# A change to a kernel

A Trainium2 kernel in raw Bass. Each change is traced through the code before it is run; then its result is given, and at the end why.

## The inputs

From the reference program:

~~~python
kernel_name = 'mk_flamingo_gated_d1_seqx_r8_9343a5'
~~~

The reference program's inputs, by name, type and shape:

~~~text
x: float32 [8, 128, 512]
ctx_4096: float32 [8, 128, 512]
mask_BxSxS2_ff1: float32 [8, 128, 128]
g_xattn: float32 [1]
g_ffn: float32 [1]
L0_xattn_wq: float32 [512, 4096]
L0_xattn_wk: float32 [512, 1024]
L0_xattn_wv: float32 [512, 1024]
L0_xattn_wo: float32 [4096, 512]
L0_ffn_W_gate: float32 [1376, 512]
L0_ffn_W_up: float32 [1376, 512]
L0_ffn_W_down: float32 [512, 1376]
~~~

## The kernel

This version passes the check below. Parts that the changes do not touch are left out, as marked.

~~~python
from contextlib import ExitStack
import concourse.bass as bass
from concourse import mybir
P = 128
F32 = mybir.dt.float32
F32R = mybir.dt.float32r
ALU = mybir.AluOpType
ACT = mybir.ActivationFunctionType
AX_X = mybir.AxisListType.X
LN_EPS = 1e-5
MASKED = -1e9
NO_BOUND = 3e38
# ... lines 13 to 34 left out
):
    B, S, DM = x.shape
    KC = DM // P
    G = wk.shape[0]
    HPG = wo.shape[1]
    FC = w_ffn.shape[0]
    HALF = B // 2
    ROWS = HALF * S
    UNITS = G * B
    PAIRS = G // 2
    assert S == P and ROWS == 512 and DM == 512 and HPG == 4 and B == 8 and G == 8
    rope_order = [(0, 0, 0), (0, 1, 0)]
    rope_order += [(0, half, 1 + h) for half in range(2) for h in range(HPG)]
    rope_order += [(g, half, j) for g in range(1, G) for half in range(2) for j in range(1 + HPG)]
    rope_no = {unit: n for n, unit in enumerate(rope_order)}
    def rope_units(g, b):
        if g + 1 == G:
            return []
        half, h = b // HALF, b % HALF
        units = [(g + 1, half, 0)] if h == 0 else []
        return units + [(g + 1, half, 1 + h)]
    def slot_of(n):
        return (n // B, n % B) if n < UNITS else None
# ... lines 58 to 63 left out
    def first_weights(u):
# ... lines 65 to 67 left out
        if at:
            gr, br = at
            if br == 0 and gr + 1 < G:
                out += [("q", gr + 1, 3)]
            if br >= 5 and gr + 2 < G:
                out += ([("k", gr + 2, 0)] if br == 5 else []) + [("q", gr + 2, br - 5)]
        if b in (1, 2) and g % 2 == 0 and g // 2 + 1 < PAIRS:
            out += [("v", g // 2 + 1, b - 1)]
        if b in (5, 7) and g + 1 < G:
# ... lines 77 to 84 stand in the diff
    def step_weights(f):
        out = [("gate", f + 1, 0), ("up", f + 1, 0)] if f + 1 < FC else []
        out += [("first", f + AHEAD_GATE + 1, 0)] if f + AHEAD_GATE + 1 < FC else []
        return out + [("down", f + 1, 0)]
    def down_of(n):
        if n in (FC - 1, FC):
            return (1, 0) if n == FC - 1 else (0, FC - 1)
        return n // FC, n % FC
    last_weights = [("down", n, 0) for n in range(FC + 1, 2 * FC)]
    blocks = [("v", 0, 0), ("v", 0, 1), ("k", 0, 0)] + [("q", 0, h) for h in range(HPG)]
    blocks += [("o", 0, h) for h in range(HPG)] + [("k", 1, 0)] + [("q", 1, h) for h in range(HPG)]
    for u in range(UNITS):
        blocks += slot_weights(u)
    blocks += bridge_weights
    for f in range(FC):
# ... lines 100 to 105 left out
    with ExitStack() as ctx:
        def sb(name, shape, dt=F32):
            return ctx.enter_context(nc.sbuf_tensor(name, shape, dt))
        def sem(name):
            return ctx.enter_context(nc.semaphore(name))
        xn_hi = sb("xn_hi", [P, 2, KC, ROWS], F32R)
        xn_lo = sb("xn_lo", [P, 2, KC, ROWS], F32R)
# ... lines 113 to 120 left out
        wo_hi = sb("wo_hi", [P, WO_SLOTS, DM], F32R)
        wo_lo = sb("wo_lo", [P, WO_SLOTS, DM], F32R)
# ... lines 123 to 128 left out
        acc = sb("acc", [P, B, DM])
        raw = sb("raw", [P, RING, DM])
        q_rot = sb("q_rot", [P, 2, HPG, ROWS])
        k_rot = sb("k_rot", [P, 2, ROWS])
        bound = sb("bound", [P, B, S])
        tables = sb("tables", [P, 4, P])
        cos_q, sin_q, cos_k, sin_k = (tables[:, n, :] for n in range(4))
        idn = sb("idn", [P, P])
        swap = sb("swap", [P, 2, ROWS])
# ... lines 138 to 155 left out
        rows_last = q_rot[:, 0, 0:2, :]
        p_scratch = nc.dram_tensor("p_scratch", (P_SLOTS, P, HPG * P), F32, kind="Internal").ap()
        bank = [ctx.enter_context(nc.psum_tensor(f"bank{n}", [P, 512], F32)) for n in range(8)]
        ps_rope = [bank[0], bank[1]]
        ps_v_first = [bank[2], bank[7], bank[5], bank[6]]
        ps_v = bank[2]
        ps_s = [bank[3], bank[7]]
        ps_o, ps_wo = bank[5], bank[6]
# ... lines 164 to 170 stand in the diff
        flat_lo = c_lo[:, :, :, :].rearrange("p a k r -> p (a k r)")
        SIDE = 2 * DM
        SIDE_COLS = DM // 2 + 2 * DM
        STORE = SIDE + 2 * SIDE_COLS
        t23_hi = wq_hi[:, :, :].rearrange("p (t k) r -> p t k r", t=2)
        t23_lo = wq_lo[:, :, :].rearrange("p (t k) r -> p t k r", t=2)
        t4_hi, t4_lo = wo_hi[:, 2:4, :], wo_lo[:, 2:4, :]
# ... lines 178 to 181 left out
        def hidden_store(v, o, k, t, flat):
            rows = v[:, :, :].rearrange("p (n b) r -> p n (b r)", n=4)
            return ([rows[:, n, :] for n in range(4)] + [o[:, n, :] for n in (0, 1, 4, 5)]
                    + [k[:, :], t[:, :], flat[:, STORE:STORE + DM]])
        late_hi = hidden_store(v_hi, wo_hi, wk_hi, pt_hi, flat_hi)
        late_lo = hidden_store(v_lo, wo_lo, wk_lo, pt_lo, flat_lo)
        x_half = q_rot[:, 1, :, :]
        x_late = q_rot[:, 0, 2:4, :]
        t_sums = [bound[:, :, :].rearrange("p b s -> p (b s)"), swap[:, :, :].rearrange("p a r -> p (a r)")]
        s_sums = k_rot[:, :, :].rearrange("p a r -> p (a r)")
# ... lines 192 to 201 stand in the diff
        w_in = [sem(f"w_in{n}") for n in range(RING)]
        out_stored = sem("out_stored")
        w_hi_ok, w_lo_ok, w_lo_dve_ok = sem("w_hi_ok"), sem("w_lo_ok"), sem("w_lo_dve_ok")
        c_hi_ok, c_lo_ok, c_lo_dve_ok = sem("c_hi_ok"), sem("c_lo_ok"), sem("c_lo_dve_ok")
        ln_stats, ln_aggr, ln_var, ln_rstd, ln_shift, ln_rows = (
            sem(n) for n in ("ln_stats", "ln_aggr", "ln_var", "ln_rstd", "ln_shift", "ln_rows"))
        half_ok = sem("half_ok")
        xt_done, xn_hi_ok, xn_lo_ok = sem("xt_done"), sem("xn_hi_ok"), sem("xn_lo_ok")
        bound_cmp, bound_ok, tanh_ok = sem("bound_cmp"), sem("bound_ok"), sem("tanh_ok")
        rope_done, swap_ok, cos_ok, sin_ok, rot_ok = (
            sem(n) for n in ("rope_done", "swap_ok", "cos_ok", "sin_ok", "rot_ok"))
        v_done, v_hi_ok, v_lo_ok = sem("v_done"), sem("v_hi_ok"), sem("v_lo_ok")
        s_done, s_bound_ok, s_max_ok, exp_ok, rinv_ok, prob_ok = (
            sem(n) for n in ("s_done", "s_bound_ok", "s_max_ok", "exp_ok", "rinv_ok", "prob_ok"))
        turned_ok, pt_hi_ok, pt_lo_ok = sem("turned_ok"), sem("pt_hi_ok"), sem("pt_lo_ok")
        p_out = [sem(f"p_out{n}") for n in range(P_SLOTS)]
        p_in = [sem(f"p_in{n}") for n in range(P_SLOTS)]
        o_done, ot_hi_ok, ot_lo_ok = sem("o_done"), sem("ot_hi_ok"), sem("ot_lo_ok")
# ... lines 220 to 227 stand in the diff
            sem(n) for n in ("p1_ok", "u2_ok", "u3_ok", "u4_ok", "c11_ok", "c22_ok", "c21_ok", "c12_ok"))
        silu_early_ok, silu_late_ok, hid_early_ok, hid_late_ok = (
            sem(n) for n in ("silu_early_ok", "silu_late_ok", "hid_early_ok", "hid_late_ok"))
        hid_hi_ok, hid_lo_ok, late_hi_ok, late_lo_ok = (
            sem(n) for n in ("hid_hi_ok", "hid_lo_ok", "late_hi_ok", "late_lo_ok"))
        dn_done, y_done, y_ok = sem("dn_done"), sem("y_done"), sem("y_ok")
# ... lines 234 to 237 left out
        def part(t, b):
            return t[:, b // HALF, :, (b % HALF) * P:(b % HALF + 1) * P]
        def c_raw(b):
            return q_rot[:, b // HALF, b % HALF, :]
        def chunks(ap):
            return ap.rearrange("p (k r) -> p k r", k=KC)
# ... lines 244 to 251 left out
        def pt(u):
            return (wq_hi[:, 0, :], wq_lo[:, 0, :]) if u >= UNITS - B and u % 2 else (pt_hi[:, :], pt_lo[:, :])
        def rotated(unit):
            g, half, j = unit
            return k_rot[:, half, :] if j == 0 else q_rot[:, half, j - 1, :]
        def v_cols(g):
            return slice((g % 2) * P, (g % 2 + 1) * P)
        def first_at(f):
            return SIDE + SIDE_COLS + (f - 2) * DM if f in (2, 3) else f % 2 * DM
        def weight(blk, hi):
# ... lines 262 to 270 left out
            if kind == "down":
                return (wd_hi if hi else wd_lo)[:, n % 2 * DM:(n % 2 + 1) * DM]
            at = {"first": first_at(n), "up": SIDE + n % 2 * SIDE_COLS, "gate": SIDE + n % 2 * SIDE_COLS + HB}[kind]
            return (flat_hi if hi else flat_lo)[:, at:at + {"first": DM, "up": HB, "gate": 2 * DM}[kind]]
        def sum_at(f, n):
            at = SIDE + f % 2 * SIDE_COLS + n * HB
            return slice(at, at + HB)
# ... lines 278 to 283 left out
        def _(sp):
# ... lines 285 to 288 left out
            def load_w(blk):
# ... lines 290 to 301 left out
                else:
                    i = down_of(i)[1] if kind == "down" else i
                    of = w_ffn[i, {"first": 0, "gate": 0, "up": 1, "down": 2}[kind]]
# ... lines 305 to 327 left out
            for b in range(1, HALF):
                load_c(b)
            load_w(("k", 0, 0))
            for b in range(HALF):
                load_x(b)
            for b in range(HALF, B):
                load_c(b)
            sp.dma_start(tables[:, :, :], rope.rearrange("n p r -> p n r")).then_inc(tables_in, 16)
            for h in range(HPG):
                load_w(("q", 0, h))
            for b in range(HALF, B):
# ... lines 339 to 358 left out
            for u in range(UNITS):
                if u + 3 < UNITS:
                    put_probs(u + 3)
                if u + 2 < UNITS:
                    for blk in slot_weights(u + 2):
                        load_w(blk)
                if u + 3 < UNITS:
# ... lines 366 to 368 left out
            for f in range(FC):
                for blk in step_weights(f):
                    load_w(blk)
            for n, blk in enumerate(last_weights):
                load_w(blk)
                if n == 4:
                    for b in range(HALF):
                        store(b)
            for b in range(HALF, B):
# ... lines 378 to 380 left out
        def _(pe):
            def product(out_ps, lhs, rhs, first=True, last=True):
                (lh, ll), (rh, rl) = lhs, rhs
                pe.matmul(out_ps, lh, rh, start=first, stop=False)
                pe.matmul(out_ps, lh, rl, start=False, stop=False)
                return pe.matmul(out_ps, ll, rh, start=False, stop=last)
            def weights_ready(blk):
                pe.wait_ge(*weight_split(blk))
# ... lines 389 to 393 left out
            def keep_clock(products):
                for _ in range(products):
                    pe.matmul(bank[3][:, 0:P], idn[:, :], idn[:, :], start=True, stop=True)
# ... lines 397 to 400 left out
            def first_transpose_x(b):
                pe.wait_ge(ln_rows, b + 1)
                if b >= 2:
                    pe.wait_ge(xn_lo_ok, b - 1)
                transpose_x(b, rows_first, ps_x_first[b % 2]).then_inc(xt_done, 1)
# ... lines 406 to 416 stand in the diff
                if pair == 0:
                    context_ready(b)
                    weights_ready(("v", 0, 1))
                    if b >= 4:
                        pe.wait_ge(v_lo_ok, b - 3)
                    ps = ps_v_first[b % 4]
                else:
                    weights_ready(("v", pair, 1))
                    pe.wait_ge(v_lo_ok, n)
                    ps = ps_v
                for k in range(KC):
                    mm = product(ps[:, 0:2 * P], (part(c_hi, b)[:, k, :], part(c_lo, b)[:, k, :]),
                                 (wv_hi[:, k, :], wv_lo[:, k, :]), k == 0, k == KC - 1)
                mm.then_inc(v_done, 1)
            def project_rope(unit):
# ... lines 432 to 435 left out
                if j == 0:
                    weights_ready(("k", g, 0))
                    w, act = (wk_hi[:, :], wk_lo[:, :]), (c_hi, c_lo)
                else:
                    weights_ready(("q", g, j - 1))
                    w, act = (wq_hi[:, j - 1, :], wq_lo[:, j - 1, :]), (xn_hi, xn_lo)
                for k in range(KC):
                    c = slice(k * P, (k + 1) * P)
# ... lines 444 to 446 left out
            def scores(u):
                g, b = u // B, u % B
                half, r = b // HALF, slice((b % HALF) * P, (b % HALF + 1) * P)
# ... lines 450 to 452 left out
                for h in range(HPG):
                    mm = pe.matmul(ps_s[u % 2][:, h * P:(h + 1) * P], q_rot[:, half, h, r], k_rot[:, half, r],
# ... lines 455 to 464 left out
            def project_out(u):
# ... lines 466 to 468 left out
                for h in range(HPG):
                    w = ("o", u // B, h)
                    weights_ready(w)
                    c = slice(h * P, (h + 1) * P)
                    product(ps_wo[:, :], (ot_hi[:, u % 2, c], ot_lo[:, u % 2, c]), (weight(w, True), weight(w, False)),
                            h == 0, h == HPG - 1).then_inc(wo_done, 1)
            def block_product(ps, a_cols, b_of):
                for k in range(2):
                    c = slice(a_cols.start + k * P, a_cols.start + (k + 1) * P)
                    mm = product(ps[:, :], (flat_hi[:, c], flat_lo[:, c]),
                                 (b_of[0][:, k, :], b_of[1][:, k, :]), k == 0, k == 1)
                return mm
            b11 = xn_hi[:, 0, 0:2, :], xn_lo[:, 0, 0:2, :]
            b21 = xn_hi[:, 0, 2:4, :], xn_lo[:, 0, 2:4, :]
            t1 = xn_hi[:, 1, 0:2, :], xn_lo[:, 1, 0:2, :]
            b22 = xn_hi[:, 1, 2:4, :], xn_lo[:, 1, 2:4, :]
            t2 = t23_hi[:, 0, :, :], t23_lo[:, 0, :, :]
            t3 = t23_hi[:, 1, :, :], t23_lo[:, 1, :, :]
            t4 = t4_hi, t4_lo
            def p1(f):
                weights_ready(("first", f, 0))
                if f == 0:
                    pe.wait_ge(xh_lo_ok, HALF)
                if f == AHEAD_GATE - 1:
                    pe.wait_ge(acc_ok, UNITS)
# ... lines 494 to 496 left out
                block_product(ps_1[f], slice(at, at + HB), b11).then_inc(p1_done, 1)
            def p2(f):
                pe.wait_ge(p1_ok, f + 1)
                at = first_at(f) + HB
                block_product(ps_1[f], slice(at, at + HB), b21).then_inc(p2_done, 1)
# ... lines 502 to 517 stand in the diff
                else:
                    pe.wait_ge(u3_ok, f)
# ... lines 520 to 529 stand in the diff
                    pe.wait_ge(hid_lo_ok, f + 1)
                    h_hi, h_lo = hid_hi[f % 2], hid_lo[f % 2]
                else:
                    pe.wait_ge(late_lo_ok, f + 1)
                    h_hi, h_lo = late_hi[f], late_lo[f]
# ... lines 535 to 540 stand in the diff
                    mm = product(ps_y[half][r][:, :], (h_hi[:, c], h_lo[:, c]), w, f == 0, f == FC - 1)
                    if f == FC - 1:
                        mm.then_inc(y_done, 1)
                if f < FC - 1:
                    mm.then_inc(dn_done, 1)
            pe.wait_ge(ident_in, 16)
# ... lines 547 to 559 left out
            pe.wait_ge(xn_lo_ok, HALF)
# ... lines 561 to 582 left out
            for u in range(UNITS):
# ... lines 584 to 587 left out
                if u + AHEAD < UNITS:
# ... lines 589 to 593 left out
                if g == G - 1 and 3 <= b <= 6:
                    last_transpose_x(b - 3)
                if g == G - 1 and b == 7:
                    last_transpose_x(4)
            project_out(UNITS - 1)
            p1(0)
            last_transpose_x(5)
            p1(1)
            p2(0)
            last_transpose_x(6)
            p1(2)
            p2(1)
            last_transpose_x(7)
# ... lines 607 to 612 stand in the diff
                if f + AHEAD_GATE < FC:
                    p1(f + AHEAD_GATE)
                p7(f)
                if f + AHEAD_GATE < FC:
                    p2(f + AHEAD_GATE)
# ... lines 618 to 624 stand in the diff
        def _(act):
            def split_c(b):
                act.wait_ge(c_in[b], 16)
                act.activation(part(c_hi, b), chunks(c_raw(b)), ACT.Copy).then_inc(c_hi_ok, 1)
            def split_w(blk):
                n = block_no[blk]
                kind, i, m = blk
                act.wait_ge(w_in[n % RING], 16 * (n // RING + 1))
                if kind == "v" and i >= 1:
                    act.wait_ge(v_done, i * B)
                elif kind == "k" and i >= 1:
                    act.wait_ge(rope_done, rope_no[(i - 1, 1, 0)] + 1)
                elif kind == "q" and i >= 1:
                    act.wait_ge(rope_done, rope_no[(i - 1, 1, 1 + m)] + 1)
                elif kind == "o" and i * HPG + m >= WO_SLOTS:
                    before = i * HPG + m - WO_SLOTS
                    act.wait_ge(wo_done, (before // HPG * B + B - 1) * HPG + before % HPG + 1)
                elif kind == "first" and i < AHEAD_GATE or kind in ("up", "gate") and i == 0:
                    act.wait_ge(rope_done, rope_no[(G - 1, 1, 0)] + 1)
                elif kind in ("up", "gate") and i == 1:
                    act.wait_ge(p2_done, AHEAD_GATE)
                elif kind == "first":
                    act.wait_ge(p2_done, i - 3 if i < AHEAD_GATE + 2 else i - 1)
                elif kind == "up":
                    act.wait_ge(p4_done, i - 1)
                elif kind == "gate":
                    act.wait_ge(p3_done, i - 1)
                elif kind == "down" and i < 2:
                    act.wait_ge(v_done, PAIRS * B)
                elif kind == "down" and i - 2 == FC:
                    act.wait_ge(y_done, HALF)
                elif kind == "down":
                    act.wait_ge(dn_done, i - 1 if i - 2 < FC else i - 2)
                src = raw[:, n % RING, :]
                if kind == "up":
                    src = src[:, HB:DM]
                elif kind == "gate":
                    act.wait_ge(s_ok, 4 * (i + 1))
                    src = s_sums
                act.activation(weight(blk, True), src, ACT.Copy).then_inc(w_hi_ok, 1)
            def take_xn(b, total, ps):
                act.wait_ge(xt_done, total + 1)
                act.activation(part(xn_hi, b), chunks(ps[:, :]), ACT.Copy).then_inc(xn_hi_ok, 1)
            def first_row(b):
                act.wait_ge(ln_shift, b // HALF + 1)
# ... lines 670 to 681 left out
            def take_x_half(b):
                act.wait_ge(xl_done, b + 1)
                act.activation(x_half[:, b, :], ps_x_last[b][:, :], ACT.Copy).then_inc(x_raw_ok, 1)
                act.wait_ge(x_raw_ok, b + 1)
                act.activation(part(xn_hi, b), chunks(x_half[:, b, :]), ACT.Copy).then_inc(xh_hi_ok, 1)
            def take_x_late(n):
                act.wait_ge(xl_done, HALF + n + 1)
                if n >= 2:
                    act.wait_ge(xt_lo_ok, n - 1)
                act.activation(x_late[:, n % 2, :], ps_x_last[HALF + n][:, :], ACT.Copy).then_inc(x_raw_ok, 1)
            def t_high(n):
                c = slice(n * P, (n + 1) * P)
                act.wait_ge(t_ok, 4 * n + 2)
                act.activation(part(xn_hi, HALF + n), chunks(x_late[:, n % 2, :]), ACT.Copy).then_inc(xt_hi_ok, 1)
                act.wait_ge(t_ok, 4 * n + 4)
                ts = t_sums[n % 2]
                act.activation(t23_hi[:, :, :, c], ts[:, 0:DM].rearrange("p (t k r) -> p t k r", t=2, k=2),
                               ACT.Copy).then_inc(t_hi_ok, 1)
                act.activation(t4_hi[:, :, c], ts[:, DM:DM + HB].rearrange("p (k r) -> p k r", k=2),
                               ACT.Copy).then_inc(t_hi_ok, 1)
            def swap_halves(unit):
# ... lines 703 to 707 left out
                act.activation(swap[0:P // 2, n % 2, :], ps[P // 2:P, :], ACT.Copy)
                act.activation(swap[P // 2:P, n % 2, :], ps[0:P // 2, :], ACT.Copy).then_inc(swap_ok, 1)
# ... lines 710 to 728 left out
            def take_probs(u):
                act.wait_ge(p_in[u % P_SLOTS], 16 * 4 * (u // P_SLOTS + 1))
                if u >= 1:
                    act.wait_ge(o_done, u - 1 if u > UNITS - B else u)
                act.activation(pt(u)[0], pt_raw[:, u % 2, :], ACT.Copy).then_inc(pt_hi_ok, 1)
# ... lines 734 to 805 left out
            normalise(2)
            take_probs(0)
            swap_halves((1, 0, 1))
            normalise(3)
            swap_halves((1, 0, 2))
# ... lines 811 to 818 stand in the diff
                if u + AHEAD - 1 < UNITS:
                    exponentials(u + AHEAD - 1)
                for blk in later_weights(u):
                    split_w(blk)
                if u + AHEAD - 1 < UNITS - HALF:
# ... lines 824 to 828 left out
                if g == G - 1:
# ... lines 830 to 838 left out
            def take_p1(f):
                act.wait_ge(p1_done, f + 1)
                if f >= PAST:
                    act.wait_ge(c11_ok, f - PAST + 1)
                    act.wait_ge(u2_ok, f - PAST + 1)
                act.activation(p_first[f % PAST], ps_1[f][:, :], ACT.Copy).then_inc(p1_ok, 1)
# ... lines 845 to 847 left out
            def late_silu(f):
                act.wait_ge(c12_ok, f + 1)
                if f >= 1:
                    act.wait_ge(hid_late_ok, f)
                act.activation(silu_late, c12, ACT.Silu).then_inc(silu_late_ok, 1)
# ... lines 853 to 856 left out
                act.activation(hid_hi[f % 2], hid_early, ACT.Copy).then_inc(hid_hi_ok, 1)
            def late_high(f):
                act.wait_ge(hid_late_ok, f + 1)
                act.activation(late_hi[f], hid_late, ACT.Copy).then_inc(late_hi_ok, 1)
            take_x_late(0)
# ... lines 862 to 881 stand in the diff
                    late_silu(f - 1)
                if f + AHEAD_GATE < FC:
                    take_p1(f + AHEAD_GATE)
                if f >= 1:
                    late_high(f - 1)
                if f + 1 < FC:
                    split_w(("gate", f + 1, 0))
                    split_w(("up", f + 1, 0))
                if f + AHEAD_GATE < FC:
                    early_silu(f + AHEAD_GATE)
                if f + AHEAD_GATE + 1 < FC:
                    split_w(("first", f + AHEAD_GATE + 1, 0))
                early_high(f)
                split_w(("down", f + 1, 0))
            late_silu(FC - 1)
            late_high(FC - 1)
# ... lines 898 to 900 left out
        def _(dve):
            def sub(out_lo, whole, hi):
                return dve.tensor_tensor(out_lo, whole, f32(hi), ALU.subtract)
            def split_c(b):
                dve.wait_ge(c_hi_ok, b + 1)
                sub(part(c_lo, b), chunks(c_raw(b)), part(c_hi, b)).then_inc(c_lo_dve_ok, 1)
            def split_w(blk):
                n = block_no[blk]
                dve.wait_ge(w_hi_ok, n + 1)
                sub(weight(blk, False), raw[:, n % RING, :], weight(blk, True)).then_inc(w_lo_dve_ok, 1)
            def ln_stat(b, total):
                if total < B:
                    dve.wait_ge(x_in[b], 16)
                else:
                    dve.wait_ge(acc_ok, UNITS - B + b + 1)
# ... lines 916 to 919 left out
            def ln_add_eps(b0, b1, aggregated):
                dve.wait_ge(ln_aggr, aggregated)
                dve.tensor_scalar(minus_mean[:, b0:b1], meanvar[:, b0:b1, 0], -1.0, None, ALU.mult)
                dve.tensor_scalar(vareps[:, b0:b1], meanvar[:, b0:b1, 1], LN_EPS, None, ALU.add).then_inc(ln_var, 1)
            def split_xn(b, total, ps):
                dve.wait_ge(xn_hi_ok, total + 1)
                sub(part(xn_lo, b), chunks(ps[:, :]), part(xn_hi, b)).then_inc(xn_lo_ok, 1)
            def first_xn(b):
                split_xn(b, b, ps_x_first[b % 2])
            def t_parts(n):
# ... lines 930 to 941 stand in the diff
            def t_low(n):
                c = slice(n * P, (n + 1) * P)
                ts = t_sums[n % 2]
# ... lines 945 to 957 stand in the diff
                if f >= 1:
# ... lines 959 to 970 stand in the diff
                if n >= 2:
                    dve.wait_ge(rot_ok, n - 1)
                dve.tensor_tensor(heads(rope_c[:, n % 2, :]), heads(ps_rope[n % 2][:, :]),
                                  over_heads(cos_k if unit[2] == 0 else cos_q), ALU.mult).then_inc(cos_ok, 1)
            def rope_sin(unit):
                n = rope_no[unit]
                dve.tensor_tensor(heads(rope_s[:, n % 2, :]), heads(swap[:, n % 2, :]),
# ... lines 978 to 981 left out
            def split_v(pair, b):
# ... lines 983 to 985 left out
                sub(v_lo[:, b, :], ps[:, 0:2 * P], v_hi[:, b, :]).then_inc(v_lo_ok, 1)
# ... lines 987 to 1002 left out
            def split_outputs(u):
                dve.wait_ge(ot_hi_ok, u + 1)
                sub(by_quarter(ot_lo[:, u % 2, :]), quarters(ps_o[:, :]), by_quarter(ot_hi[:, u % 2, :])).then_inc(ot_lo_ok, 1)
            def add_out(u):
                dve.wait_ge(wo_done, HPG * (u + 1))
                b = u % B
                dve.scalar_tensor_tensor(out=acc[:, b, :], in0=ps_wo[:, :], scalar=gate_tanh[:, 0:1],
                                         in1=acc[:, b, :], op0=ALU.mult, op1=ALU.add).then_inc(acc_ok, 1)
# ... lines 1011 to 1022 left out
            for b in range(HALF):
                ln_moments(b, b)
            ln_add_eps(0, HALF, HALF)
# ... lines 1026 to 1040 left out
            for b in range(HALF, B):
                ln_moments(b, b)
            ln_add_eps(HALF, B, B)
# ... lines 1044 to 1079 left out
            for u in range(UNITS):
                g, b = slot_of(u)
                split_outputs(u)
                if u + AHEAD - 2 < UNITS:
                    turn_probs(u + AHEAD - 2)
                if u + AHEAD - 1 < UNITS:
                    invert_sums(u + AHEAD - 1)
                if u >= 1:
                    add_out(u - 1)
                if g == G - 1 and b >= 1:
                    ln_stat(b - 1, B + b - 1)
                if u + AHEAD < UNITS:
                    row_max(u + AHEAD)
                if g == G - 1 and b >= 1:
# ... lines 1094 to 1101 stand in the diff
                    rotate(unit)
            def early_gate(f):
                dve.wait_ge(p2_done, f + 1)
                if f >= PAST:
                    dve.wait_ge(hid_early_ok, f - PAST + 1)
                dve.tensor_tensor(silu_early[f % PAST], ps_1[f][:, :], p_first[f % PAST], ALU.add).then_inc(c11_ok, 1)
            def second_u(f):
                dve.wait_ge(p6_done, f + 1)
                if f >= 1:
                    dve.wait_ge(u3_ok, f)
                dve.tensor_tensor(u2, ps_64[:, :], p_first[f % PAST], ALU.add).then_inc(u2_ok, 1)
            def fourth_u(f):
                dve.wait_ge(u2_ok, f + 1)
# ... lines 1115 to 1121 stand in the diff
                    dve.wait_ge(c21_ok, f)
                dve.tensor_tensor(u3, ps_7[:, :], u2, ALU.add).then_inc(u3_ok, 1)
            def late_up(f):
# ... lines 1125 to 1131 stand in the diff
                    dve.wait_ge(hid_early_ok, f)
                dve.tensor_tensor(c21, ps_64[:, :], u3, ALU.add).then_inc(c21_ok, 1)
                dve.wait_ge(silu_early_ok, f + 1)
                dve.wait_ge(c21_ok, f + 1)
                if f >= 1:
                    dve.wait_ge(hid_lo_ok, f)
                dve.tensor_tensor(hid_early, c21, silu_early[f % PAST], ALU.mult).then_inc(hid_early_ok, 1)
            def early_low(f):
                dve.wait_ge(hid_hi_ok, f + 1)
                sub(hid_lo[f % 2], hid_early, hid_hi[f % 2]).then_inc(hid_lo_ok, 1)
            def late_gate(f):
                dve.wait_ge(p3_done, f + 1)
# ... lines 1144 to 1150 stand in the diff
                if f >= 1:
                    dve.wait_ge(late_lo_ok, f)
                dve.tensor_tensor(hid_late, silu_late, c22[f % 2], ALU.mult).then_inc(hid_late_ok, 1)
            def late_low(f):
                dve.wait_ge(late_hi_ok, f + 1)
                sub(late_lo[f], hid_late, late_hi[f]).then_inc(late_lo_ok, 1)
            def add_y(b):
# ... lines 1158 to 1170 stand in the diff
            t_parts(3)
            t_low(2)
            early_gate(2)
            t_low(3)
            early_gate(3)
            for f in range(FC):
                second_u(f)
                fourth_u(f)
# ... lines 1179 to 1185 stand in the diff
                late_up(f)
                if f + AHEAD_GATE < FC:
                    early_gate(f + AHEAD_GATE)
                early_hidden(f)
                late_gate(f)
                early_low(f)
            late_hidden(FC - 1)
            late_low(FC - 1)
# ... lines 1194 to 1196 left out
        def _(pool):
            def sub(out_lo, whole, hi):
                return pool.tensor_tensor(out_lo, whole, f32(hi), ALU.subtract)
            def split_c(b):
                pool.wait_ge(c_hi_ok, b + 1)
                sub(part(c_lo, b), chunks(c_raw(b)), part(c_hi, b)).then_inc(c_lo_ok, 1)
            def split_w(blk):
                n = block_no[blk]
                pool.wait_ge(w_hi_ok, n + 1)
                src = {"up": raw[:, n % RING, HB:DM], "gate": s_sums}.get(blk[0], raw[:, n % RING, :])
                sub(weight(blk, False), src, weight(blk, True)).then_inc(w_lo_ok, 1)
# ... lines 1208 to 1214 left out
            def ln_last(b):
                pool.wait_ge(ln_aggr, B + b + 1)
                pool.tensor_scalar(minus_mean[:, b:b + 1], meanvar[:, b:b + 1, 0], -1.0, None, ALU.mult)
                pool.tensor_scalar(vareps[:, b:b + 1], meanvar[:, b:b + 1, 1], LN_EPS, None, ALU.add).then_inc(ln_var, 1)
                ln_scale(b, b + 1, 2 + b + 1)
            def rotate(unit):
                n = rope_no[unit]
                pool.wait_ge(cos_ok, n + 1)
                pool.wait_ge(sin_ok, n + 1)
                pool.tensor_tensor(rotated(unit), rope_c[:, n % 2, :], rope_s[:, n % 2, :], ALU.add).then_inc(rot_ok, 1)
            def normalise(u):
                pool.wait_ge(rinv_ok, u + 1)
# ... lines 1227 to 1232 stand in the diff
            def split_probs(u):
                pool.wait_ge(pt_hi_ok, u + 1)
                hi, lo = pt(u)
                sub(lo, pt_raw[:, u % 2, :], hi).then_inc(pt_lo_ok, 1)
            pool.memset(minus_half[:, :], -0.5).then_inc(half_ok, 1)
            pool.wait_ge(half_ok, 1)
# ... lines 1239 to 1241 left out
            ln_scale(0, HALF, 1)
# ... lines 1243 to 1247 left out
            ln_scale(HALF, B, 2)
# ... lines 1249 to 1260 left out
            split_w(("q", 1, 2))
            rotate((1, 0, 0))
            split_probs(0)
            split_w(("q", 1, 3))
            rotate((1, 0, 1))
# ... lines 1266 to 1273 stand in the diff
                    ln_last(b - 1)
                for blk in slot_weights(u):
                    split_w(blk)
                for unit in units_in(u):
# ... lines 1278 to 1287 stand in the diff
            for blk in last_weights:
                split_w(blk)
def rope_tables(n_rows, dim, np):
    inv_freq = 1.0 / np.float32(10000.0) ** (np.arange(0, dim, 2, dtype=np.float32) / np.float32(dim))
    ang = np.arange(n_rows, dtype=np.float32)[:, None] * inv_freq[None, :].astype(np.float32)
# ... lines 1293 to 1297 left out
def kernel(x, ctx_4096, mask_BxSxS2_ff1, g_xattn, g_ffn, L0_xattn_wq, L0_xattn_wk, L0_xattn_wv, L0_xattn_wo,
# ... lines 1299 to 1305 left out
    B, S, DM = x.shape
    KC, G = DM // P, wk.shape[1] // P
    HPG = wq.shape[1] // (G * P)
    F = w_gate.shape[0]
    FC = -(-F // P)
    pad = FC * P - F
    def kcols(w, heads):
        return w.reshape(KC, P, G, heads, P).transpose(2, 3, 1, 0, 4).reshape(G, heads, P, KC * P)
    def chunked(w):
        return np.pad(w, ((0, pad), (0, 0))).reshape(FC, P, KC, P).transpose(0, 3, 2, 1).reshape(FC, P, KC * P)
    wv_pairs = wv.reshape(2, KC // 2, P, G // 2, 2 * P).transpose(3, 0, 2, 1, 4).reshape(G // 2, 2, P, KC * P)
    down = np.pad(w_down.T, ((0, pad), (0, 0))).reshape(FC, P, DM)
    gates = np.empty((P, 2), x.dtype)
    gates[:, 0], gates[:, 1] = g_x[0], g_f[0]
    arrays = {
# ... lines 1321 to 1327 left out
        "wo": wo.reshape(G, HPG, P, DM),
        "w_ffn": np.stack([chunked(w_gate), chunked(w_up), down], axis=1),
# ... lines 1330 to 1335 left out
    out = nc.dram_tensor("out_0", (B, S, DM), F32, kind="ExternalOutput").ap()
# ... lines 1337 to 1339 left out
~~~

## The check

Each version is built for the chip and then run in the instruction-level simulator with its race detector on. The run must end, and the outputs must be finite and agree with the reference within bounds. A version can fail by a data race, a semaphore race, a deadlock, NaN or inf, wrong values, a read of memory that it has not written, or a refusal by the build. The simulator fills memory that was never written with NaN and refuses most reads of bytes that still belong to an earlier tile. The race detector takes semaphore waits and drains, with what follows from them, as order. Queue order serves between TensorE's matmuls and transposes, except in the row-tile case below; on another engine it does not order a compute instruction's write after an earlier compute instruction's read, whatever the distance. It also counts as data races, when nothing orders them, two engines on one PSUM bank and 32-partition quadrant, reads included; two matmuls from different row tiles of one tiling mode into one bank and quadrant; and two Pool instructions in which different Q7 cores both read or both write the same 16 partitions, the cores being counted from each operand's start partition. A wait on an engine's compute instruction covers its earlier compute instructions. Most reads of SBUF or PSUM bytes last written under another tensor's name are refused, padding included.

## Change 1, to the kernel above

~~~diff
--- before.py
+++ after.py
@@ -77,8 +77,12 @@
             out += [("o", g + 1, (b - 5) // 2)]
         if g == G - 1:
             out += {1: [("first", 0, 0)], 2: [("first", 1, 0)], 4: [("first", 2, 0)], 5: [("first", 3, 0)],
-                    6: [("gate", 0, 0), ("up", 0, 0)], 7: [("down", 0, 0)]}.get(b, [])
+                    6: [("down", 0, 0)], 7: [("gate", 0, 0), ("up", 0, 0)]}.get(b, [])
         return out
+    def probs_in(u):
+        if u < UNITS - B:
+            return [u + 1]
+        return [n for n in ([u + 1, u + 2] if u == UNITS - B else [u + 2]) if n < UNITS]
     def slot_weights(u):
         return first_weights(u) + later_weights(u)
     bridge_weights = [("first", 4, 0)]
@@ -164,7 +168,8 @@
         ps_x_first = [bank[4], bank[3]]
         ps_x_last = [bank[2], bank[4], bank[2], bank[4], bank[3], bank[7], bank[2], bank[4]]
         ps_1 = [bank[n] for n in (0, 1, 5, 6)] + [bank[0]] * (FC - AHEAD_GATE)
-        ps_7, ps_64, ps_53 = bank[1], bank[3], bank[7]
+        ps_7, ps_64, ps_5 = bank[1], bank[3], bank[7]
+        ps_3 = [bank[2]] + [bank[7]] * (FC - 1)
         ps_y = [[bank[5], bank[6], bank[2], bank[4]], [bank[0], bank[1], bank[3], bank[7]]]
         HB = 2 * P
         flat_hi = c_hi[:, :, :, :].rearrange("p a k r -> p (a k r)")
@@ -192,10 +197,10 @@
         p_first = [prob[:, n, :, :].rearrange("p h k -> p (h k)") for n in range(2)]
         p_first += [pt_raw[:, 0, :], pt_raw[:, 1, :], turned[:, :]]
         silu_early = [rope_c[:, 0, :], rope_c[:, 1, :], rope_s[:, 0, :], rope_s[:, 1, :], swap[:, 0, :]]
-        u2, u3 = swap[:, 1, :], tables[:, :, :].rearrange("p n r -> p (n r)")
+        u2, u3 = q_rot[:, 1, 2, :], tables[:, :, :].rearrange("p n r -> p (n r)")
         c21, hid_early, c12, silu_late = (q_rot[:, 0, n, :] for n in range(4))
         c22 = [q_rot[:, 1, n, :] for n in range(2)]
-        hid_late, u4 = q_rot[:, 1, 2, :], q_rot[:, 1, 3, :]
+        hid_late, u4 = swap[:, 1, :], q_rot[:, 1, 3, :]
         ident_in, tables_in, mask_in, gates_in = sem("ident_in"), sem("tables_in"), sem("mask_in"), sem("gates_in")
         x_in = [sem(f"x_in{b}") for b in range(B)]
         c_in = [sem(f"c_in{b}") for b in range(B)]
@@ -220,8 +225,8 @@
         wo_done, acc_ok = sem("wo_done"), sem("acc_ok")
         xl_done, x_raw_ok, xh_hi_ok, xh_lo_ok = (
             sem(n) for n in ("xl_done", "x_raw_ok", "xh_hi_ok", "xh_lo_ok"))
-        t_ok, xt_hi_ok, xt_lo_ok, t_hi_ok, t_lo_ok = (
-            sem(n) for n in ("t_ok", "xt_hi_ok", "xt_lo_ok", "t_hi_ok", "t_lo_ok"))
+        t_ok, xt_hi_ok, xt_lo_ok, t_hi_ok, t_lo_ok, t4_lo_ok = (
+            sem(n) for n in ("t_ok", "xt_hi_ok", "xt_lo_ok", "t_hi_ok", "t_lo_ok", "t4_lo_ok"))
         s_ok = sem("s_ok")
         p1_done, p2_done, p3_done, p4_done, p5_done, p6_done, p7_done = (sem(f"p{n}_done") for n in range(1, 8))
         p1_ok, u2_ok, u3_ok, u4_ok, c11_ok, c22_ok, c21_ok, c12_ok = (
@@ -406,11 +411,11 @@
             def last_transpose_x(b):
                 pe.wait_ge(ln_rows, B + b + 1)
                 if 2 <= b < HALF:
-                    pe.wait_ge(x_raw_ok, b - 1)
+                    pe.wait_ge(xh_lo_ok, b - 1)
                 elif b in (HALF, HALF + 1):
                     pe.wait_ge(exp_ok, UNITS - HALF - 1 + b)
                 elif b >= HALF + 2:
-                    pe.wait_ge(x_raw_ok, b - HALF + 1)
+                    pe.wait_ge(xh_lo_ok, b - HALF + 1)
                 transpose_x(b, rows_last, ps_x_last[b]).then_inc(xl_done, 1)
             def project_v(pair, b):
                 n = pair * B + b
@@ -502,16 +507,15 @@
             def p6(f):
                 weights_ready(("up", f, 0))
                 if f == 0:
-                    pe.wait_ge(t_lo_ok, 2 * HALF)
+                    pe.wait_ge(t_lo_ok, HALF)
                 else:
                     pe.wait_ge(c21_ok, f)
                 block_product(ps_64, sum_at(f, 2), t2).then_inc(p6_done, 1)
             def p5(f):
-                if f == 0:
-                    pe.wait_ge(xt_lo_ok, HALF)
-                else:
+                if f >= 1:
                     pe.wait_ge(c12_ok, f)
-                block_product(ps_53, sum_at(f, 1), t1).then_inc(p5_done, 1)
+                    pe.wait_ge(c22_ok, f)
+                block_product(ps_5, sum_at(f, 1), t1).then_inc(p5_done, 1)
             def p7(f):
                 if f == 0:
                     pe.wait_ge(c11_ok, AHEAD_GATE)
@@ -520,10 +524,16 @@
                 block_product(ps_7, sum_at(f, 3), t3).then_inc(p7_done, 1)
             def p4(f):
                 pe.wait_ge(u2_ok, f + 1)
+                if f == 0:
+                    pe.wait_ge(t4_lo_ok, HALF)
                 block_product(ps_64, sum_at(f, 0), t4).then_inc(p4_done, 1)
             def p3(f):
-                pe.wait_ge(c22_ok, f + 1)
-                block_product(ps_53, sum_at(f, 4), b22).then_inc(p3_done, 1)
+                if f == 0:
+                    weights_ready(("up", 0, 0))
+                    pe.wait_ge(xt_lo_ok, HALF)
+                else:
+                    pe.wait_ge(c22_ok, f + 1)
+                block_product(ps_3[f], sum_at(f, 4), b22).then_inc(p3_done, 1)
             def down(n):
                 half, f = down_of(n)
                 if half == 0:
@@ -535,6 +545,8 @@
                 weights_ready(("down", n, 0))
                 w = weight(("down", n, 0), True), weight(("down", n, 0), False)
                 for r in range(HALF):
+                    if n == 0 and r == 2:
+                        pe.wait_ge(c12_ok, 1)
                     if half == 1 and f == 0 and r >= 1:
                         pe.wait_ge((u3_ok, c21_ok, c12_ok)[r - 1], FC)
                     c = slice(r * P, (r + 1) * P)
@@ -607,6 +619,7 @@
             p1(3)
             p2(2)
             p2(3)
+            p3(0)
             for f in range(FC):
                 p6(f)
                 p5(f)
@@ -618,7 +631,8 @@
                 if f >= 1:
                     down(f - 1)
                 p4(f)
-                p3(f)
+                if f >= 1:
+                    p3(f)
             for n in range(FC - 1, 2 * FC):
                 down(n)
         @block.scalar
@@ -811,8 +825,8 @@
             for u in range(UNITS):
                 g, b = slot_of(u)
                 take_outputs(u)
-                if u + 1 < UNITS:
-                    take_probs(u + 1)
+                for n in probs_in(u):
+                    take_probs(n)
                 if g < G - 1:
                     for blk in first_weights(u):
                         split_w(blk)
@@ -862,20 +876,20 @@
             last_row(6)
             take_p1(0)
             take_x_late(1)
+            take_p1(1)
             t_high(0)
             last_row(7)
-            take_p1(1)
+            take_p1(2)
+            take_x_late(2)
+            split_w(("first", 4, 0))
+            t_high(1)
+            take_p1(3)
+            take_x_late(3)
             early_silu(0)
-            split_w(("first", 4, 0))
-            take_x_late(2)
-            t_high(1)
-            take_p1(2)
-            take_x_late(3)
+            t_high(2)
             early_silu(1)
-            t_high(2)
+            t_high(3)
             early_silu(2)
-            take_p1(3)
-            t_high(3)
             early_silu(3)
             for f in range(FC):
                 if f >= 1:
@@ -930,12 +944,12 @@
                 late, ts = x_late[:, n % 2, :], t_sums[n % 2]
                 dve.wait_ge(x_raw_ok, HALF + n + 1)
                 if n >= 2:
-                    dve.wait_ge(t_lo_ok, 2 * (n - 1))
+                    dve.wait_ge(t_lo_ok, n - 1)
+                    dve.wait_ge(t4_lo_ok, n - 1)
                 dve.tensor_tensor(ts[:, HB:DM], late[:, HB:DM], late[:, 0:HB], ALU.subtract).then_inc(t_ok, 1)
                 dve.wait_ge(t_ok, 4 * n + 1)
                 dve.tensor_tensor(late[:, 0:HB], late[:, 0:HB], x_half[:, n, 0:HB], ALU.subtract).then_inc(t_ok, 1)
-                dve.wait_ge(t_ok, 4 * n + 2)
-                dve.tensor_tensor(ts[:, 0:HB], late[:, HB:DM], late[:, 0:HB], ALU.subtract).then_inc(t_ok, 1)
+                dve.tensor_tensor(ts[:, 0:HB], ts[:, HB:DM], x_half[:, n, 0:HB], ALU.add).then_inc(t_ok, 1)
                 dve.wait_ge(t_ok, 4 * n + 3)
                 dve.tensor_tensor(ts[:, DM:DM + HB], x_half[:, n, HB:DM], ts[:, 0:HB],
                                   ALU.subtract).then_inc(t_ok, 1)
@@ -945,13 +959,10 @@
                 dve.wait_ge(t_hi_ok, 2 * n + 1)
                 sub(t23_lo[:, :, :, c], ts[:, 0:DM].rearrange("p (t k r) -> p t k r", t=2, k=2),
                     t23_hi[:, :, :, c]).then_inc(t_lo_ok, 1)
-                dve.wait_ge(t_hi_ok, 2 * n + 2)
-                sub(t4_lo[:, :, c], ts[:, DM:DM + HB].rearrange("p (k r) -> p k r", k=2),
-                    t4_hi[:, :, c]).then_inc(t_lo_ok, 1)
             def x_half_low(b):
                 dve.wait_ge(xh_hi_ok, b + 1)
-                sub(part(xn_lo, b), chunks(x_half[:, b, :]), part(xn_hi, b)).then_inc(xh_lo_ok, 1)
-            def weight_sums(f):
+                sub(part(xn_lo, b), chunks(ps_x_last[b][:, :]), part(xn_hi, b)).then_inc(xh_lo_ok, 1)
+            def weight_sums(f, which):
                 up, gate = block_no[("up", f, 0)], block_no[("gate", f, 0)]
                 dve.wait_ge(w_in[up % RING], 16 * (up // RING + 1))
                 dve.wait_ge(w_in[gate % RING], 16 * (gate // RING + 1))
@@ -959,12 +970,14 @@
                     dve.wait_ge(*weight_split(("gate", f - 1, 0)))
                 u, g = raw[:, up % RING, :], raw[:, gate % RING, :]
                 s1, s2, s3, s4 = (s_sums[:, n * HB:(n + 1) * HB] for n in range(4))
-                dve.tensor_tensor(s1, u[:, 0:HB], u[:, HB:DM], ALU.add).then_inc(s_ok, 1)
-                dve.tensor_tensor(s3, g[:, 0:HB], u[:, 0:HB], ALU.subtract).then_inc(s_ok, 1)
-                dve.wait_ge(s_ok, 4 * f + 1)
-                dve.tensor_tensor(s2, s1, g[:, 0:HB], ALU.subtract).then_inc(s_ok, 1)
-                dve.wait_ge(s_ok, 4 * f + 3)
-                dve.tensor_tensor(s4, g[:, HB:DM], s2, ALU.subtract).then_inc(s_ok, 1)
+                if 1 in which:
+                    dve.tensor_tensor(s1, u[:, 0:HB], u[:, HB:DM], ALU.add).then_inc(s_ok, 1)
+                    dve.tensor_tensor(s3, g[:, 0:HB], u[:, 0:HB], ALU.subtract).then_inc(s_ok, 1)
+                if 2 in which:
+                    dve.wait_ge(s_ok, 4 * f + 1)
+                    dve.tensor_tensor(s2, s1, g[:, 0:HB], ALU.subtract).then_inc(s_ok, 1)
+                    dve.wait_ge(s_ok, 4 * f + 3)
+                    dve.tensor_tensor(s4, g[:, HB:DM], s2, ALU.subtract).then_inc(s_ok, 1)
             def rope_cos(unit):
                 n = rope_no[unit]
                 dve.wait_ge(swap_ok, n + 1)
@@ -1094,8 +1107,8 @@
                     ln_moments(b - 1, B + b - 1)
                 if g == G - 1 and b >= 4:
                     x_half_low(b - 4)
-                if g == G - 1 and b == 5:
-                    weight_sums(0)
+                if g == G - 1 and b in (5, 6):
+                    weight_sums(0, (b - 4,))
                 if g % 2 == 1 and g // 2 + 1 < PAIRS:
                     split_v(g // 2 + 1, b)
                 for unit in units_in(u):
@@ -1115,7 +1128,7 @@
                 dve.wait_ge(p5_done, f + 1)
                 if f >= 1:
                     dve.wait_ge(c12_ok, f)
-                dve.tensor_tensor(u4, ps_53[:, :], u2, ALU.add).then_inc(u4_ok, 1)
+                dve.tensor_tensor(u4, ps_5[:, :], u2, ALU.add).then_inc(u4_ok, 1)
             def third_u(f):
                 dve.wait_ge(p7_done, f + 1)
                 if f >= 1:
@@ -1125,7 +1138,7 @@
                 dve.wait_ge(u3_ok, f + 1)
                 if f >= 2:
                     dve.wait_ge(hid_late_ok, f - 1)
-                dve.tensor_tensor(c22[f % 2], ps_53[:, :], u3, ALU.add).then_inc(c22_ok, 1)
+                dve.tensor_tensor(c22[f % 2], ps_5[:, :], u3, ALU.add).then_inc(c22_ok, 1)
             def early_hidden(f):
                 dve.wait_ge(p4_done, f + 1)
                 if f >= 1:
@@ -1144,7 +1157,7 @@
                 dve.wait_ge(u4_ok, f + 1)
                 if f >= 1:
                     dve.wait_ge(silu_late_ok, f)
-                dve.tensor_tensor(c12, ps_53[:, :], u4, ALU.add).then_inc(c12_ok, 1)
+                dve.tensor_tensor(c12, ps_3[f][:, :], u4, ALU.add).then_inc(c12_ok, 1)
             def late_hidden(f):
                 dve.wait_ge(silu_late_ok, f + 1)
                 dve.wait_ge(c22_ok, f + 1)
@@ -1158,13 +1171,13 @@
                 dve.wait_ge(y_done, b + 1)
                 dve.scalar_tensor_tensor(out=acc[:, b, :], in0=ps_y[b // HALF][b % HALF][:, :], scalar=gate_tanh[:, 1:2],
                                          in1=acc[:, b, :], op0=ALU.mult, op1=ALU.add).then_inc(y_ok, 1)
-            t_parts(0)
             add_out(UNITS - 1)
             ln_stat(B - 1, 2 * B - 1)
             ln_moments(B - 1, 2 * B - 1)
+            t_parts(0)
             t_parts(1)
+            t_low(0)
             early_gate(0)
-            t_low(0)
             t_parts(2)
             t_low(1)
             early_gate(1)
@@ -1179,7 +1192,7 @@
                 if f >= 1:
                     late_hidden(f - 1)
                 if f + 1 < FC:
-                    weight_sums(f + 1)
+                    weight_sums(f + 1, (1, 2))
                 if f >= 1:
                     late_low(f - 1)
                 third_u(f)
@@ -1227,6 +1240,11 @@
                 p4 = prob[:, u % 2, :, :]
                 pool.tensor_tensor(p4, p4, rinv[:, u % 4, :].unsqueeze(2).broadcast_to([P, HPG, P]),
                                    ALU.mult).then_inc(prob_ok, 1)
+            def t4_low(n):
+                c = slice(n * P, (n + 1) * P)
+                pool.wait_ge(t_hi_ok, 2 * n + 2)
+                sub(t4_lo[:, :, c], t_sums[n % 2][:, DM:DM + HB].rearrange("p (k r) -> p k r", k=2),
+                    t4_hi[:, :, c]).then_inc(t4_lo_ok, 1)
             def xt_low(n):
                 pool.wait_ge(xt_hi_ok, n + 1)
                 sub(part(xn_lo, HALF + n), chunks(x_late[:, n % 2, :]), part(xn_hi, HALF + n)).then_inc(xt_lo_ok, 1)
@@ -1266,8 +1284,8 @@
             rotate((1, 0, 2))
             for u in range(UNITS):
                 g, b = slot_of(u)
-                if u + 1 < UNITS:
-                    split_probs(u + 1)
+                for n in probs_in(u):
+                    split_probs(n)
                 if UNITS - HALF <= u + AHEAD - 1 < UNITS:
                     normalise(u + AHEAD - 1)
                 if g == G - 1 and b >= 1:
@@ -1278,10 +1296,14 @@
                     rotate(unit)
             ln_last(B - 1)
             xt_low(0)
+            t4_low(0)
+            split_w(("first", 4, 0))
             xt_low(1)
-            split_w(("first", 4, 0))
+            t4_low(1)
             xt_low(2)
+            t4_low(2)
             xt_low(3)
+            t4_low(3)
             for f in range(FC):
                 for blk in step_weights(f):
                     split_w(blk)
~~~

### Trace

1. The diff, hunk by hunk.
 - Slot lists: `down 0` moves to b=6 and gate/up 0 to b=7. `probs_in(u)` is new.
 - Banks: `ps_53` becomes `ps_5` (bank 7) and `ps_3` (bank 2 for f=0, then bank 7).
 - Buffers: u2 and hid_late swap places (q_rot[:,1,2], swap[:,1]).
 - Semaphore `t4_lo_ok` is new.
 - PE: `last_transpose_x` waits xh_lo_ok. Waits of p6, p5, p4 and p3 change, down(0) gains a wait, and p3(0) moves before the loop.
 - ACT: probs loop and preamble order.
 - DVE: t_parts algebra and waits, t_low halved, x_half_low reads PSUM, weight_sums split in two, u4/c22/c12 read new names, preamble order.
 - Pool: t4_low added, probs loop, preamble order.

2. Weight order. `blocks`, ACT and Pool all take their order from the same slot lists, so block numbers follow the move. Gate still precedes up. ACT splits gate 0 at u=63 and waits s_ok 4. DVE issues s1 and s3 at u=61, s2 and s4 at u=62. s2 waits 1, s4 waits 3, and the increments total 4. The s_sums layout and the values are unchanged.

3. Could DVE u=61 wait for ever on the gate/up load? SP issues it at step u=61 (`slot_weights(u + 2)`), after put_probs(63). `turn_probs` for 63 is issued at DVE u=65-AHEAD. The preamble's `normalise(3)` before a loop that starts at AHEAD-1 suggests AHEAD=5, so that is u=60. RING is left out, but the earlier block first 3 (at b=5) splits without needing weight_sums. The printed lines show no cycle.

4. probs_in: u=0..55 gives 1..56, u=56 gives 57 and 58, u=57 gives 59, and u=61 gives 63. Each unit appears once, in order. Does take_probs(58) overwrite pt_hi while unit 56 is still read? It waits `o_done` for 57, which covers unit 56, and take_outputs(56) precedes it. take_probs(59) writes wq[:,0] and waits 58, so unit 57 is read. Pool's low half follows pt_hi_ok. take_probs(58) at ACT u=56 needs turn 58 at DVE u=55, which does not depend on it. The fetch lines are left out; a fetch of 59 would need split_probs(57), at Pool u=56, before split 58. Closed as far as printed.

5. x_half_low reads `ps_x_last[b]`. It waits xh_hi_ok b+1, after ACT's copy out of that bank, so ACT and DVE do not meet there. Transpose 2 waits xh_lo_ok 1, 3 waits 2, 6 waits 3 and 7 waits 4: each is the previous reader of bank 2 or 4. PE b=5 issues transpose 2 and DVE b=4 issues x_half_low(0), so there is no cycle.

6. t_parts arithmetic, with late halves L0, L1 and x_half halves X0, X1. The old third result was L1-(L0-X0). The new one is (L1-L0)+X0, the same up to rounding. It reads ts[HB:DM] from op 1, covered by wait 4n+1. Op 4 waits 4n+3. ACT's xt_hi waits 4n+2, so op 2 has finished. take_x_late(n+2) waits xt_lo_ok n+1, which follows t_ok 4n+2 and so covers ops 1 and 2; op 3 no longer reads late.

7. Reuse of t_sums: t_parts(2) waits t_lo_ok 1 and t4_lo_ok 1, t_parts(3) waits 2 and 2. These cover DVE and Pool readers, and through t_hi_ok also ACT. t4_low is an SBUF-only Pool operation, starting at partition 0, so it is legal. Its destination wo_lo slots 2:4 were last read by project_out. t_high(0) follows t_parts(0), now behind add_out(63), which waits wo_done 256.

8. u2 at q_rot[:,1,2] is x_half[2]. Does queue order alone protect DVE's earlier reads? second_u(0) waits p6_done 1, p6(0) waits t_lo_ok 4, and t_low(3) follows t_parts(3), so the reads are covered. u4 over x_half[3] gets the same cover. hid_late at swap[:,1] overlaps t_sums[1], read by t4_low(3). p4(0) waits t4_lo_ok 4 and early_hidden(0) waits p4_done 1 before late_hidden(0). silu_early[4] in swap[:,0] follows p2(4), behind p6(0).

9. Preamble progress. PE runs p1(0), transpose 5, p1(1), p2(0), transpose 6, p1(2), p2(1), transpose 7, p1(3).
 - ACT's take_p1(1) needs nothing from last_row(7).
 - take_p1(2) needs transpose 6, whose row is last_row(6), issued earlier.
 - take_x_late(2) needs xt_low(0), behind t_high(0), issued earlier.
 - `first 4` waits p2_done 1, and p2(0) needs only p1_ok 1.
 - Pool splits it after t4_low(0) and before xt_low(1), as ACT does.
 - take_p1(3) needs acc_ok 64, and add_out(63) now comes first on DVE.
 - take_x_late(3) needs xt_low(1), behind t_high(1).
 - early_silu(0), t_high(2), early_silu(1), t_high(3) match DVE's early_gate(0), t_parts(2), early_gate(1), t_parts(3).
 - early_gate(2) and (3) follow t_low(2) and t_low(3), both served.

 No cycle appears.

10. p3(0) writes bank 2 after weights and xt_lo_ok 4. That chain passes t_high(3), after ACT's take_x_late(2) read of bank 2. c12(0) reads it after p3_done 1. down(0) r=2 writes bank 2 after c12_ok 1. Bank 7: p5(0) is after the same wait on PE; p5(1) waits c22_ok 1, after u4 and c22 read; p3(1) waits c22_ok 2; p5(2) waits c12_ok 2. The rule in the Trainium skill's "PSUM — Partial Sum Buffer" about two engines in one bank and quadrant is kept.

11. Moving p3(0) first weakens p3_done 1. `split_w(("gate", 2, 0))` waits `p3_done, i - 1` = 1 and overwrites columns that p5, p6 and p7(0) read. Is that a race? At ACT f=1, late_silu(0) comes first and waits c12_ok 1. DVE's late_gate(0) follows early_hidden(0), which waited p4_done 1, and PE issued p4(0) after p6, p5 and p7(0). The reads are ordered. Gate 3 waits p3_done 2, back in the old order. Pool's low half follows w_hi_ok.

12. c12(0) overwrites x_late[0]. ACT and Pool reads are covered by xt_lo_ok 4 through p3_done. p5(0) dropped its xt_lo wait, but p3(0) on the same queue holds it, and p7/p6 have t_lo_ok 4.

13. Every dropped wait has a replacement or is no longer needed. The riskiest new access is gate 2 over the gate 0 sums, closed by `act.wait_ge(c12_ok, f + 1)` in late_silu(0). What stays open is in left-out lines (the SP fetch, RING). The forecast is a pass.

Verdict before the run: it passes the check (chance of passing: 83 in 100).

### Result

The version passed the check.

## Why change 1 passed

A near version failed with a data race:

~~~text
RaceCondition: Single-core race (core 0)
WRITE(swap) without proper synchronization with prior op READ(swap) which is Pool instruction #284, but this WRITE is only synchronized with Pool instructions through #283.
Prior Instruction I-9943 :  PL TensorTensor wait:S[t_hi_ok]>=8 out=[dt.float32r@wo_lo_set+1408:[[3072, 128], [512, 2], [1, 128]]] in=[dt.float32@swap_set+512:[[1024, 128], [1, 256]], dt.float32@wo_hi_set+1408:[[3072, 128], [512, 2], [1, 128]]] op=AluOpType.subtract  update:S[t4_lo_ok]++1
[cut]
~~~

From that version to this one:

~~~diff
--- before.py
+++ after.py
@@ -198,8 +198,8 @@
         p_first += [pt_raw[:, 0, :], pt_raw[:, 1, :], turned[:, :]]
         silu_early = [rope_c[:, 0, :], rope_c[:, 1, :], rope_s[:, 0, :], rope_s[:, 1, :], swap[:, 0, :]]
-        u2, u3 = swap[:, 1, :], tables[:, :, :].rearrange("p n r -> p (n r)")
+        u2, u3 = q_rot[:, 1, 2, :], tables[:, :, :].rearrange("p n r -> p (n r)")
         c21, hid_early, c12, silu_late = (q_rot[:, 0, n, :] for n in range(4))
         c22 = [q_rot[:, 1, n, :] for n in range(2)]
-        hid_late, u4 = q_rot[:, 1, 2, :], q_rot[:, 1, 3, :]
+        hid_late, u4 = swap[:, 1, :], q_rot[:, 1, 3, :]
         ident_in, tables_in, mask_in, gates_in = sem("ident_in"), sem("tables_in"), sem("mask_in"), sem("gates_in")
         x_in = [sem(f"x_in{b}") for b in range(B)]
~~~

The easiest break is the second half of `swap`. `t_sums[1]` puts its columns DM to DM+HB in `swap[:, 1, :]`, and this change gives their low split to Pool as `t4_low(3)`. Beside its weights, `p6(0)` now waits only `pe.wait_ge(t_lo_ok, HALF)`, which says nothing about that Pool read.

The near version kept `u2` in `swap[:, 1, :]`. The message's prior read, at `swap_set+512` with `S[t_hi_ok]>=8`, is `t4_low(3)`, since 2·3+2 = 8. The writer is cut from the message; likely it is `second_u(0)`, which waits `p6_done` 1. Its known Pool order then ends at instruction #283, likely `xt_low(3)`, which PE reaches through `xt_lo_ok` before `p3(0)`.

In the passing version `u2` sits in `q_rot[:, 1, 2, :]`. Its earlier readers on ACT and DVE are covered by `t_low(3)`. The new owner of the swap half, `hid_late`, is first written after `early_hidden(0)` has waited `p4_done` 1, and `p4(0)` waits `pe.wait_ge(t4_lo_ok, HALF)`, the count after `t4_low(3)`. The rule, from the check's statement and the message, is that a compute instruction's write needs a chain of waits or drains reaching every earlier read of its bytes, except where both are TensorE instructions in queue order.

On a chip. No chip run of this version is shown, and a pass in the simulator leaves that open.

The trace in hindsight. The forecast was right. Step 8 decided it: it put `t4_low(3)`'s read in `swap[:, 1, :]` and closed it with `t4_lo_ok` 4 through `p4_done` 1, the order that the near version's writer lacked. Step 13 named a different access, gate 2, as the riskiest; step 11 had closed that one soundly. Step 3 rested on AHEAD being 5, inferred from the preamble, and on an unprinted RING; step 4 rested on the unprinted fetch of the probabilities. The pass settles both doubts for the checker.

To carry over. When a last read of a shared buffer moves to another engine with its own semaphore, check that the next writer of those bytes has a wait chain reaching that new semaphore, and not only the semaphore of the part that stayed.
